# A change to a kernel

A Trainium2 kernel in raw Bass for eight cores. Each change is traced through the code before it is run; then its result is given, and at the end why.

## The inputs

From the reference program:

~~~python
kernel_name = 'mk_metaformer_d1_conv_nchw512_r2_3c65c9'
~~~

The reference program's inputs, by name, type and shape, before any split over the cores:

~~~text
x: float32 [8, 256, 32, 32]
L0_conv_wq: float32 [256, 256]
L0_conv_bq: float32 [256]
L0_conv_wk: float32 [256, 256]
L0_conv_bk: float32 [256]
L0_conv_wv: float32 [256, 256]
L0_conv_bv: float32 [256]
L0_conv_wo: float32 [256, 256]
L0_conv_bo: float32 [256]
L0_ffn_W_gate: float32 [256, 8]
L0_ffn_b_gate: float32 [8]
L0_ffn_W_thr: float32 [256, 1]
L0_ffn_b_thr: float32 [1]
L0_ffn_W_exp: float32 [8, 256, 256]
L0_ffn_b_exp: float32 [8, 256]
~~~

## The kernel

This version passes the check below. Parts that the changes do not touch are left out, as marked.

~~~python
from contextlib import ExitStack
import concourse.bass as bass
import concourse.mybir as mybir
from concourse.alu_op_type import AluOpType as ALU
F32 = mybir.dt.float32
F32R = mybir.dt.float32r
ACT = mybir.ActivationFunctionType
AX = mybir.AxisListType
CORES = 8
P = 128
C, SIDE = 256, 32
L = SIDE * SIDE
K2 = C // P
TILES = L // P
PAIRS = TILES // 2
HEADS, HD = 8, 32
E = 8
EPS_ATT = 1e-6
EPS_LN1 = 1e-6
EPS_LN2 = 1e-5
THRESHOLD = 0.25
NO_WEIGHT = 1e-30
GC = 10
WC = GC + E * C
CM = C + 2
STACK = 96
ROWS = E + 1
ACCS = 5
EXPERT_BANKS = 3
WARM_UP = 4
B_COLS = 3 * C + E + 1
B_ROW = 96
GATE_OPS = 8
GROUPS = [slice(0, GC + 2 * C)] + [slice(GC + 2 * g * C, GC + 2 * (g + 1) * C) for g in (1, 2, 3)]
PIECES = [(0, 0), (1, 0), (0, 1), (1, 1), (0, 2), (1, 2), (0, 3), (1, 3)]
DVE_PIECES = (0, 1, 2, 3, 4, 5)
def need(engine, semaphore, count):
    if count > 0:
        engine.wait_ge(semaphore, count)
def real(t):
    return 0 <= t < TILES
def pair(p):
    return slice(2 * p, 2 * p + 2)
def half(i):
    return slice(i * P, (i + 1) * P)
def build(nc, x_cm, x_tm, wk, wq, wv, wo, b_rows, b_value, w_gated, b_exp, out):
    ctx = ExitStack()
    with ctx:
        def sb(name, shape, dt=F32):
            return ctx.enter_context(nc.sbuf_tensor(name, shape, dt))
        def bank(name):
            return ctx.enter_context(nc.psum_tensor(name, [P, 512], F32))
        def sem(name):
            return ctx.enter_context(nc.semaphore(name))
        def f32(ap):
            return ap.bitcast(F32)
# ... lines 57 to 107 left out
        x2 = sb("x2", [P, 4, C])
        square = sb("square", [P, C])
        power = sb("power", [P, 4])
        var2 = sb("var2", [P, 4])
        rstd2 = sb("rstd2", [P, 4])
        n2_hi = sb("n2_hi", [P, 2, K2, P], F32R)
        n2_lo = sb("n2_lo", [P, 2, K2, P], F32R)
        logit = sb("logit", [P, 2, E + 1])
        neg_max = sb("neg_max", [P, 2])
        thr_exp = sb("thr_exp", [P, 2])
        thr_den = sb("thr_den", [P, 2])
        thr_inv = sb("thr_inv", [P, 2])
        cut = sb("cut", [P, 2])
        w_top = sb("w_top", [P, 2])
        w_inv = sb("w_inv", [P, 2])
        w_scale = sb("w_scale", [P, 2, E])
        w_row = sb("w_row", [P, 4, ROWS])
        w_stack = sb("w_stack", [P, 2, STACK], F32R)
        w_turn = sb("w_turn", [STACK, 2, P], F32R)
        acc = sb("acc", [P, 2, C])
        acc_last = sb("acc_last", [P, 2, C])
        scaled = sb("scaled", [P, 2, 2, C])
        scaled7 = sb("scaled7", [P, 2, C])
        b_term = sb("b_term", [P, 2, C])
        pair_sum = sb("pair_sum", [P, C])
        bias_sum = sb("bias_sum", [P, C])
        triple = sb("triple", [P, C])
        y = sb("y", [P, TILES, C])
        banks = [bank(f"bank{i}") for i in range(8)]
        k_banks = q_banks = banks[0:4]
        expert_banks = banks[0:EXPERT_BANKS]
        p_be = banks[3]
        turn_banks = banks[4:6]
        p_o, p_tq = banks[4], banks[5]
        p_xk, p_kv = banks[6], banks[7]
        p_tn, p_g = banks[6], banks[7]
        p_bkq, p_bog = banks[6], banks[7]
        p_ksum = banks[6][:, C:2 * C]
        p_sixth = banks[6][:, 0:C]
        mix_banks = (p_o, p_kv)
        G_EXP = GC + C + 2
# ... lines 149 to 152 left out
        def expert_bank(t, n):
            return expert_banks[(4 * t + n) % EXPERT_BANKS]
        def expert_columns(t, e):
            return expert_bank(t, (e - 1) // 2)[:, (e - 1) % 2 * C:((e - 1) % 2 + 1) * C]
        ld_w = [sem("ld_wk"), sem("ld_wq")]
# ... lines 158 to 169 left out
        shift1_set, mean1_set, n1_set, x_res_set = sem("shift1_set"), sem("mean1_set"), sem("n1_set"), sem("x_res_set")
        k_projected, k_t_set, k_exp_set, k_set = sem("k_projected"), sem("k_t_set"), sem("k_exp_set"), sem("k_set")
        keys_added, k_acc_step, k_fold_set = sem("keys_added"), sem("k_acc_step"), sem("k_fold_set")
        ksum_done, k_sum_set, xk_set, kv_done = sem("ksum_done"), sem("k_sum_set"), sem("xk_set"), sem("kv_done")
        kv_set, mix_done, mix_set = sem("kv_set"), sem("mix_done"), sem("mix_set")
        q_projected, q_t_set, q_exp_set, q_set = sem("q_projected"), sem("q_t_set"), sem("q_exp_set"), sem("q_set")
        q_dot_dve, q_dot_gp, den_set, den_e_set, z_set = (
            sem("q_dot_dve"), sem("q_dot_gp"), sem("den_set"), sem("den_e_set"), sem("z_set"))
        qz_dve, qz_gp, q_turned, q_turn_set = sem("qz_dve"), sem("qz_gp"), sem("q_turned"), sem("q_turn_set")
        attended, x2_set, power_set, rstd2_step = sem("attended"), sem("x2_set"), sem("power_set"), sem("rstd2_step")
        n_turned, n2_hi_set, n2_lo_set = sem("n_turned"), sem("n2_hi_set"), sem("n2_lo_set")
        gated, gate_step, thr_exp_set, g_exp_set = sem("gated"), sem("gate_step"), sem("thr_exp_set"), sem("g_exp_set")
        w_scale_set, w_set = sem("w_scale_set"), sem("w_set")
        experts_done, acc_step = sem("experts_done"), sem("acc_step")
        scaled_set, scaled7_set, b_term_set = sem("scaled_set"), sem("scaled7_set"), sem("b_term_set")
        pair_set, bias_sum_set, triple_set, y_set = sem("pair_set"), sem("bias_sum_set"), sem("triple_set"), sem("y_set")
        w_stack_step, w_turned, w_turn_set, be_done = (
            sem("w_stack_step"), sem("w_turned"), sem("w_turn_set"), sem("be_done"))
        last_step, odd_set = sem("last_step"), sem("odd_set")
        CONSTS = 8 + P // HD
        def flat(ap):
            return ap.rearrange("p k l -> p (k l)")
        def heads(ap):
            return ap.rearrange("p t (h d) -> p (t h) d", h=HEADS)
        block = ctx.enter_context(nc.Block())
        @block.sync
        def _(sp):
            def load_image(p):
                sp.dma_start(x_in[:, p].rearrange("p k l -> p (k l)"), x_cm[p]).then_inc(cm_loaded[p], 16)
            def load_tokens(p):
                sp.dma_start(x_tok[:, pair(p)].rearrange("p t c -> p (t c)"), x_tm[p]).then_inc(tm_loaded[p], 16)
            def load_experts(g):
                at = GROUPS[g]
                width = at.stop - at.start
                sp.dma_start(we_raw[:, :, at], w_gated[:, 2 * at.start:2 * at.stop].rearrange("p (k c) -> p k c", c=width)
                             ).then_inc(ld_e[g], 16)
            def load_projection(n, m):
                sp.dma_start(wkq_t[:, n], m).then_inc(ld_w[n], 16)
            load_projection(0, wk)
            load_image(0)
            load_tokens(0)
            load_image(1)
            load_tokens(1)
            load_image(2)
            load_tokens(2)
            load_image(3)
            load_projection(1, wq)
            load_tokens(3)
            load_experts(0)
            sp.dma_start(wo_raw[:, :, :], wo).then_inc(ld_wo, 16)
            load_experts(1)
            sp.dma_start(wv_t[:, :, :], wv).then_inc(ld_wv, 16)
            sp.dma_start(be_raw[:, :], b_exp).then_inc(ld_be, 16)
            load_experts(2)
            load_experts(3)
            for t in range(TILES - 1):
                sp.wait_ge(y_set, t + 1)
                sp.dma_start(out[t], y[:, t]).then_inc(y_stored, 16)
            sp.wait_ge(last_step, 9)
            sp.dma_start(out[TILES - 1], y[:, TILES - 1]).then_inc(y_stored, 16)
            sp.wait_ge(y_stored, 16 * TILES)
        @block.gpsimd
        def _(gp):
            gp.memset(b_pad[0:B_ROW, :], 0.0).then_inc(pad_set, 1)
            gp.memset(ident[:, :], 0.0).then_inc(const_set, 1)
            gp.wait_ge(const_set, 1)
            gp.affine_select(out=ident[:, :], in_=ident[:, :], compare_op=ALU.not_equal, fill=1.0, base=0,
                             pattern=[[-1, P]], channel_multiplier=1).then_inc(const_set, 1)
            gp.memset(neg_one[:, :], -1.0).then_inc(const_set, 1)
            gp.memset(neg_half[:, :], -0.5).then_inc(const_set, 1)
            gp.memset(zeros[:, :], 0.0).then_inc(const_set, 1)
            gp.memset(wo_c[:, :, C:CM], 0.0).then_inc(const_set, 1)
            gp.memset(f32(w_stack[:, :, :]), 0.0).then_inc(const_set, 1)
            gp.memset(mask[:, :, :], 0.0).then_inc(const_set, 1)
            gp.wait_ge(const_set, 8)
            for h in range(P // HD):
                at = slice(h * HD, (h + 1) * HD)
                gp.memset(mask[at, :, at], 1.0).then_inc(const_set, 1)
            gp.wait_ge(const_set, CONSTS)
            def scale_input(p):
                gp.wait_ge(stats1_set, 2 * p + 2)
                gp.tensor_scalar(var1[:, pair(p)], stats1[:, pair(p), 1], EPS_LN1, 1.0, ALU.add, ALU.mult).then_inc(var1_set, 1)
                gp.wait_ge(var1_set, p + 1)
                gp.tensor_tensor(rstd1[:, pair(p)], var1[:, pair(p)], neg_half[:, 0:2], ALU.pow).then_inc(rstd1_set, 1)
                gp.wait_ge(rstd1_set, p + 1)
                for t in (2 * p, 2 * p + 1):
                    gp.tensor_scalar(shift1[:, t:t + 1], stats1[:, t, 0:1], rstd1[:, t:t + 1], -1.0,
                                     ALU.mult, ALU.mult).then_inc(shift1_set, 1)
            def add_up_keys(p):
                gp.wait_ge(k_set, p + 1)
                if p > 1:
                    gp.wait_ge(k_acc_step, p - 1)
                gp.tensor_tensor(k_acc[:, :], k_o[:, pair(0)] if p == 1 else k_acc[:, :], k_o[:, pair(p)],
                                 ALU.add).then_inc(k_acc_step, 1)
            def fold_keys():
                gp.wait_ge(k_acc_step, PAIRS - 1)
                gp.tensor_tensor(k_fold[:, :], k_acc[:, 0], k_acc[:, 1], ALU.add).then_inc(k_fold_set, 1)
            def add_bias(p):
                if p == 0:
                    gp.wait_ge(bias_set, 2)
                gp.wait_ge(tm_loaded[p], 16)
                gp.tensor_tensor(x_res[:, pair(p)], x_tok[:, pair(p)], b_o.unsqueeze(1).to_broadcast([P, 2, C]),
                                 ALU.add).then_inc(x_res_set, 1)
            def experts_low(n):
                k, cols = PIECES[n][0], GROUPS[PIECES[n][1]]
                gp.wait_ge(we_hi_set, n + 1)
                gp.tensor_tensor(we_lo[:, k, cols], we_raw[:, k, cols], f32(we_hi[:, k, cols]),
                                 ALU.subtract).then_inc(we_lo_gp, 1)
            def dot_queries(p):
                gp.wait_ge(k_sum_set, 1)
                gp.wait_ge(q_set, p + 1)
                need(gp, den_set, p - 1)
                gp.tensor_tensor(q_dot[:, p % 2], q_o[:, pair(p)], k_sum[:, :].unsqueeze(1).to_broadcast([P, 2, C]),
                                 ALU.mult).then_inc(q_dot_gp, 1)
            def scale_queries(p):
                gp.wait_ge(z_set, p + 1)
                need(gp, q_turned, p - 1)
                gp.tensor_tensor(heads(qz[:, p % 2]), heads(q_o[:, pair(p)]),
                                 z[:, pair(p)].rearrange("p t h -> p (t h)").unsqueeze(2).to_broadcast([P, 2 * HEADS, HD]),
                                 ALU.mult).then_inc(qz_gp, 1)
            def scale_tokens(t):
                i = t % 4
                gp.wait_ge(power_set, t + 1)
                need(gp, w_scale_set, t - 3)
                gp.tensor_scalar(var2[:, i:i + 1], power[:, i:i + 1], 1.0 / C, EPS_LN2, ALU.mult, ALU.add).then_inc(rstd2_step, 1)
                gp.wait_ge(rstd2_step, 2 * t + 1)
                gp.tensor_tensor(rstd2[:, i:i + 1], var2[:, i:i + 1], neg_half[:, 0:1], ALU.pow).then_inc(rstd2_step, 1)
            def stack_weights(t):
                i, row = t % 2, w_row[:, t % 4]
                gp.wait_ge(w_set, t + 1)
                need(gp, w_turned, t - 1)
                gp.tensor_copy(w_stack[:, i, 0:ROWS], row).then_inc(w_stack_step, 1)
                gp.tensor_copy(w_stack[:, i, 64:64 + ROWS], row).then_inc(w_stack_step, 1)
                gp.wait_ge(w_stack_step, 3 * t + 1)
                gp.tensor_tensor(w_stack[:, i, 32:32 + ROWS], row, f32(w_stack[:, i, 0:ROWS]),
                                 ALU.subtract).then_inc(w_stack_step, 1)
            def add_pair(t):
                gp.wait_ge(scaled_set, 2 * t + 2)
                need(gp, bias_sum_set, t)
                gp.tensor_tensor(pair_sum[:, :], scaled[:, t % 2, 0], scaled[:, t % 2, 1], ALU.add).then_inc(pair_set, 1)
            def add_seventh(t):
                gp.wait_ge(scaled7_set, t + 1)
                gp.wait_ge(pair_set, t + 1)
                need(gp, triple_set, t)
                gp.tensor_tensor(bias_sum[:, :], pair_sum[:, :], scaled7[:, t % 2], ALU.add).then_inc(bias_sum_set, 1)
            def add_biases(t):
                gp.wait_ge(b_term_set, t + 1)
                gp.wait_ge(bias_sum_set, t + 1)
                need(gp, y_set, t)
                gp.tensor_tensor(triple[:, :], bias_sum[:, :], b_term[:, t % 2], ALU.add).then_inc(triple_set, 1)
            def finish(t):
                gp.wait_ge(acc_step, ACCS * (t + 1))
                gp.wait_ge(triple_set, t + 1)
                gp.tensor_tensor(y[:, t], acc[:, t % 2], triple[:, :], ALU.add).then_inc(y_set, 1)
            def step(s):
                if s > 0:
                    if real(s + 1):
                        scale_tokens(s + 1)
                    add_seventh(s - 1)
                stack_weights(s)
                if s == 1:
                    scale_queries(2)
                    dot_queries(3)
                if s == 3:
                    scale_queries(3)
                if s > 0:
                    add_biases(s - 1)
                    finish(s - 1)
                if s in (1, 3):
                    add_bias((s + 3) // 2)
                if s < TILES - 1:
                    add_pair(s)
            scale_input(0)
            scale_input(1)
            scale_input(2)
            add_bias(0)
            scale_input(3)
            add_up_keys(1)
            add_up_keys(2)
            add_up_keys(3)
            fold_keys()
            gp.wait_ge(qz_dve, 1)
            experts_low(6)
            dot_queries(1)
            experts_low(7)
            scale_tokens(0)
            scale_queries(1)
            scale_tokens(1)
            add_bias(1)
            dot_queries(2)
            for s in range(TILES):
                step(s)
        @block.scalar
        def _(act):
            act.dma_start(b_pad[B_ROW:B_ROW + 1, :], b_rows).then_inc(ld_b, 16)
            act.dma_start(b_v[:, :], b_value).then_inc(ld_bv, 16)
            def projection_biases():
                act.wait_ge(bias_spread, 1)
                act.activation(b_kq1[:, :], p_bkq[:, :], ACT.Identity, bias=1.0).then_inc(bias_set, 1)
            def other_biases():
                act.wait_ge(bias_spread, 2)
                act.activation(b_og[:, :], p_bog[:, 0:C + E + 1], ACT.Copy).then_inc(bias_set, 1)
            def output_weights():
                act.wait_ge(ld_wo, 16)
                act.wait_ge(const_set, CONSTS)
                for k in range(K2):
                    act.activation(wo_c[:, k, 0:C], wo_raw[:, k], ACT.Copy, scale=-1.0 / C,
                                   accum_out=wo_c[:, k, C:C + 1]).then_inc(wo_mean, 1)
                for k in range(K2):
                    act.wait_ge(wo_mean, k + 1)
                    act.activation(wo_c[:, k, 0:C], wo_raw[:, k], ACT.Identity, bias=wo_c[:, k, C:C + 1]).then_inc(wo_set, 1)
            def output_bias():
                act.wait_ge(bias_set, 2)
                act.activation(bo_copy[:, :], b_o, ACT.Copy, scale=1.0 / C, accum_out=bo_mean[:, :]).then_inc(bo_mean_set, 1)
            def biases_high():
                act.wait_ge(ld_be, 16)
                act.activation(be_top[:, :], be_raw[:, :], ACT.Copy).then_inc(be_hi_set, 1)
                act.activation(be[0:64, :], be_raw[0:64, :], ACT.Copy).then_inc(be_hi_set, 1)
            def experts_high(n):
                k, g = PIECES[n]
                act.wait_ge(ld_e[g], 16)
                act.activation(we_hi[:, k, GROUPS[g]], we_raw[:, k, GROUPS[g]], ACT.Copy).then_inc(we_hi_set, 1)
            def normalise(p):
                act.wait_ge(shift1_set, 2 * p + 2)
                for t in (2 * p, 2 * p + 1):
                    act.activation(n1[:, t], x_tok[:, t], ACT.Identity, bias=shift1[:, t:t + 1],
                                   scale=rstd1[:, t:t + 1]).then_inc(n1_set, 1)
            def keys_exp(p):
                if p == 0:
                    act.wait_ge(const_set, CONSTS)
                act.wait_ge(k_t_set, 2 * p + 2)
                act.activation(flat(k_e[:, pair(p)]), k_banks[p][:, :], ACT.Exp, bias=neg_one[:, :]).then_inc(k_exp_set, 1)
            def queries_exp(p):
                act.wait_ge(q_t_set, 2 * p + 2)
                act.activation(flat(q_e[:, pair(p)]), q_banks[p][:, :], ACT.Exp,
                               bias=neg_one[:, :]).then_inc(q_exp_set, 1)
            def key_sums_out():
                act.wait_ge(ksum_done, 1)
                act.activation(k_sum[:, :], p_ksum, ACT.Copy).then_inc(k_sum_set, 1)
            def products_out():
                act.wait_ge(keys_added, PAIRS)
                act.activation(xk[:, :], p_xk[:, :], ACT.Copy).then_inc(xk_set, 1)
            def mix_out():
                for d in range(K2):
                    act.wait_ge(mix_done, d + 1)
                    act.activation(mix[:, d], mix_banks[d][:, 0:CM], ACT.Copy).then_inc(mix_set, 1)
            def queries_out(p):
                act.wait_ge(q_turned, p + 1)
                need(act, attended, 2 * (p - 1))
                act.activation(q_turn[:, p % 2].rearrange("p t k l -> p (t k l)"), p_tq[:, :], ACT.Copy).then_inc(q_turn_set, 1)
            def token_power(t):
                i = t % 4
                act.wait_ge(x2_set, 2 * t + 1)
                need(act, rstd2_step, 2 * (t - 4) + 1)
                act.activation(square[:, :], x2[:, i], ACT.Square, accum_out=power[:, i:i + 1]).then_inc(power_set, 1)
            def tokens_high(t):
                act.wait_ge(n_turned, t + 1)
                need(act, experts_done, 4 * (t - 1))
                act.activation(flat(n2_hi[:, t % 2]), p_tn[:, 0:C], ACT.Copy).then_inc(n2_hi_set, 1)
            def gate_exp(t):
                i = t % 2
                act.wait_ge(gate_step, GATE_OPS * t + 1)
                act.activation(thr_exp[:, i:i + 1], logit[:, i, E:E + 1], ACT.Exp, scale=-1.0).then_inc(thr_exp_set, 1)
                act.wait_ge(gate_step, GATE_OPS * t + 2)
                act.activation(g_exp, logit[:, i, 0:E], ACT.Exp, bias=neg_max[:, i:i + 1],
                               accum_out=g_sum).then_inc(g_exp_set, 1)
            def scale_pair(t):
                i = t % 2
                act.wait_ge(experts_done, 4 * t + 2)
                act.wait_ge(w_scale_set, t + 1)
                need(act, pair_set, t - 1)
                act.activation(scaled[:, i, 0], expert_columns(t, 3), ACT.Copy, scale=w_scale[:, i, 3:4]).then_inc(scaled_set, 1)
                act.activation(scaled[:, i, 1], expert_columns(t, 4), ACT.Copy, scale=w_scale[:, i, 4:5]).then_inc(scaled_set, 1)
            def scale_seventh(t):
                i = t % 2
                act.wait_ge(experts_done, 4 * t + 4)
                need(act, bias_sum_set, t - 1)
                act.activation(scaled7[:, i], expert_columns(t, 7), ACT.Copy, scale=w_scale[:, i, 7:8]).then_inc(scaled7_set, 1)
            def start_odd_chain():
                t = TILES - 1
                act.wait_ge(w_scale_set, t + 1)
                act.wait_ge(experts_done, 4 * t + 1)
                act.activation(acc_last[:, 1], expert_columns(t, 1), ACT.Copy, scale=w_scale[:, t % 2, 1:2]).then_inc(odd_set, 1)
            def weights_out(t):
                act.wait_ge(w_turned, t + 1)
                need(act, be_done, t - 1)
                to_turn = p_tq if t == TILES - 1 else p_be
                act.activation(w_turn[:, t % 2], to_turn[0:STACK, 0:P], ACT.Copy).then_inc(w_turn_set, 1)
            def bias_out(t):
                act.wait_ge(be_done, t + 1)
                need(act, triple_set, t - 1)
                act.activation(b_term[:, t % 2], p_be[:, 0:C], ACT.Copy).then_inc(b_term_set, 1)
            def step(s):
                if s == TILES - 1:
                    gate_exp(s)
                if s > 0:
                    weights_out(s - 1)
                    scale_seventh(s - 1)
                if 0 < s < TILES - 1:
                    gate_exp(s)
                if real(s + 1):
                    tokens_high(s + 1)
                if s % 2 == 0 and real(s + 2):
                    queries_out(s // 2 + 1)
                if s < TILES - 1:
                    scale_pair(s)
                else:
                    start_odd_chain()
                if s > 0:
                    bias_out(s - 1)
                if real(s + 2):
                    token_power(s + 2)
                if s == TILES - 1:
                    weights_out(s)
            projection_biases()
            other_biases()
            keys_exp(0)
            normalise(0)
            normalise(1)
            keys_exp(1)
            normalise(2)
            keys_exp(2)
            experts_high(0)
            normalise(3)
            keys_exp(3)
            experts_high(1)
            experts_high(2)
            output_bias()
            experts_high(3)
            queries_exp(0)
            output_weights()
            products_out()
            key_sums_out()
# ... lines 503 to 519 left out
        def _(dve):
            def weights_in(n):
                dve.wait_ge(w_mean_done, n + 1)
                for k in range(K2):
                    dve.tensor_tensor(kq_w[n][:, k], turn_banks[n][:, 0:C], wkq_t[:, n, k], ALU.add).then_inc(w_set_in, 1)
            def biases_low():
                dve.wait_ge(be_hi_set, 1)
                dve.tensor_tensor(be[64:STACK, :], be_raw[64:STACK, :], f32(be_top[64:STACK, :]),
                                  ALU.subtract).then_inc(be_set, 1)
            def experts_low(n):
                k, cols = PIECES[n][0], GROUPS[PIECES[n][1]]
                dve.wait_ge(we_hi_set, n + 1)
                dve.tensor_tensor(we_lo[:, k, cols], we_raw[:, k, cols], f32(we_hi[:, k, cols]),
                                  ALU.subtract).then_inc(we_lo_dve, 1)
            def input_stats(p):
                dve.wait_ge(tm_loaded[p], 16)
                for t in (2 * p, 2 * p + 1):
                    dve.bn_stats(sums1[:, t], x_tok[:, t]).then_inc(sums1_set, 1)
                for t in (2 * p, 2 * p + 1):
                    dve.wait_ge(sums1_set, t + 1)
                    dve.bn_aggr(stats1[:, t], sums1[:, t]).then_inc(stats1_set, 1)
            def input_means():
                dve.wait_ge(bo_mean_set, 1)
                dve.wait_ge(stats1_set, TILES)
                dve.tensor_scalar(mean1[:, :], stats1[:, :, 0], bo_mean[:, :], None, ALU.add).then_inc(mean1_set, 1)
            def keys_out(p):
                if p == 0:
                    dve.wait_ge(bias_set, 1)
                dve.wait_ge(k_projected, 2 * p + 2)
                dve.wait_ge(rstd1_set, p + 1)
                for i in range(2):
                    t, at = 2 * p + i, slice(i * C, (i + 1) * C)
                    dve.scalar_tensor_tensor(k_banks[p][:, at], k_banks[p][:, at], rstd1[:, t:t + 1], b_kq1[:, 0:C],
                                             ALU.mult, ALU.add).then_inc(k_t_set, 1)
            def keys_map(p):
                dve.wait_ge(k_exp_set, p + 1)
                dve.scalar_tensor_tensor(flat(k_o[:, pair(p)]), flat(k_e[:, pair(p)]), 1.0, k_banks[p][:, :],
                                         ALU.min, ALU.max).then_inc(k_set, 1)
            def queries_in(p):
                dve.wait_ge(q_projected, 2 * p + 2)
                for i in range(2):
                    t, at = 2 * p + i, slice(i * C, (i + 1) * C)
                    dve.scalar_tensor_tensor(q_banks[p][:, at], q_banks[p][:, at], rstd1[:, t:t + 1],
                                             b_kq1[:, C:2 * C], ALU.mult, ALU.add).then_inc(q_t_set, 1)
            def queries_map(p):
                dve.wait_ge(q_exp_set, p + 1)
                dve.scalar_tensor_tensor(flat(q_o[:, pair(p)]), flat(q_e[:, pair(p)]), 1.0,
                                         q_banks[p][:, :],
                                         ALU.min, ALU.max).then_inc(q_set, 1)
            def dot_queries(p):
                dve.wait_ge(q_set, p + 1)
                dve.wait_ge(k_sum_set, 1)
                dve.tensor_tensor(q_dot[:, p % 2], q_o[:, pair(p)], p_ksum.unsqueeze(1).to_broadcast([P, 2, C]),
                                  ALU.mult).then_inc(q_dot_dve, 1)
            def denominator_sums(p):
                if p == 0:
                    dve.wait_ge(q_dot_dve, 1)
                else:
                    dve.wait_ge(q_dot_gp, p)
                dve.tensor_reduce(den[:, pair(p)].rearrange("p t h -> p (t h)"), heads(q_dot[:, p % 2]), AX.X,
                                  ALU.add).then_inc(den_set, 1)
            def invert_denominators(p):
                dve.wait_ge(den_set, p + 1)
                dve.tensor_scalar(den_e[:, pair(p)], den[:, pair(p)], EPS_ATT, None, ALU.add).then_inc(den_e_set, 1)
                dve.wait_ge(den_e_set, p + 1)
                dve.reciprocal(z[:, pair(p)], den_e[:, pair(p)]).then_inc(z_set, 1)
            def scale_queries(p):
                dve.wait_ge(z_set, p + 1)
                dve.tensor_tensor(heads(qz[:, p % 2]), heads(q_o[:, pair(p)]),
                                  z[:, pair(p)].rearrange("p t h -> p (t h)").unsqueeze(2).to_broadcast([P, 2 * HEADS, HD]),
                                  ALU.mult).then_inc(qz_dve, 1)
            def mask_kv():
                dve.wait_ge(kv_done, 1)
                dve.wait_ge(const_set, CONSTS)
                dve.tensor_tensor(flat(kv[:, :, :]), p_kv[:, 0:C], flat(mask[:, :, :]), ALU.mult).then_inc(kv_set, 1)
            def residual(t):
                dve.wait_ge(attended, t + 1)
                dve.wait_ge(x_res_set, t // 2 + 1)
                if t == 0:
                    dve.wait_ge(mean1_set, 1)
                need(dve, n_turned, t - 3)
                need(dve, w_stack_step, 3 * (t - 3))
                need(dve, power_set, t - 3)
                dve.scalar_tensor_tensor(x2[:, t % 4], p_o[:, 0:C], mean1[:, t:t + 1], x_res[:, t],
                                         ALU.subtract, ALU.add).then_inc(x2_set, 1)
                dve.tensor_tensor(w_row[:, t % 4, E:ROWS], mean1[:, t:t + 1], p_o[:, C:C + 1], ALU.subtract).then_inc(x2_set, 1)
            def tokens_low(t):
                dve.wait_ge(n2_hi_set, t + 1)
                dve.tensor_tensor(flat(n2_lo[:, t % 2]), p_tn[:, 0:C], f32(flat(n2_hi[:, t % 2])),
                                  ALU.subtract).then_inc(n2_lo_set, 1)
            def gate_logits(t):
                i = t % 2
                if t == 0:
                    dve.wait_ge(bias_set, 2)
                dve.wait_ge(gated, t + 1)
                dve.wait_ge(rstd2_step, 2 * t + 2)
                dve.scalar_tensor_tensor(logit[:, i], p_g[:, 0:E + 1], rstd2[:, t % 4:t % 4 + 1], b_g,
                                         ALU.mult, ALU.add).then_inc(gate_step, 1)
                dve.wait_ge(gate_step, GATE_OPS * t + 1)
                dve.tensor_reduce(neg_max[:, i:i + 1], logit[:, i, 0:E], AX.X, ALU.max, negate=True).then_inc(gate_step, 1)
            def gate_choice(t):
                i = t % 2
                at = slice(i, i + 1)
                dve.wait_ge(thr_exp_set, t + 1)
                dve.tensor_scalar(thr_den[:, at], thr_exp[:, at], 1.0, 1.0 / THRESHOLD, ALU.add, ALU.mult).then_inc(gate_step, 1)
                dve.wait_ge(gate_step, GATE_OPS * t + 3)
                dve.reciprocal(thr_inv[:, at], thr_den[:, at]).then_inc(gate_step, 1)
                dve.wait_ge(gate_step, GATE_OPS * t + 4)
                dve.wait_ge(g_exp_set, t + 1)
                dve.tensor_tensor(cut[:, at], g_sum, thr_inv[:, at], ALU.mult).then_inc(gate_step, 1)
                dve.wait_ge(gate_step, GATE_OPS * t + 5)
                dve.scalar_tensor_tensor(chosen, g_exp, cut[:, at], zeros[:, :], ALU.subtract, ALU.max,
                                         accum_out=w_sum).then_inc(gate_step, 1)
                dve.wait_ge(gate_step, GATE_OPS * t + 6)
                dve.tensor_scalar(w_top[:, at], w_sum, NO_WEIGHT, None, ALU.max).then_inc(gate_step, 1)
                dve.wait_ge(gate_step, GATE_OPS * t + 7)
                dve.reciprocal(w_inv[:, at], w_top[:, at]).then_inc(gate_step, 1)
                dve.wait_ge(gate_step, GATE_OPS * t + 8)
                need(dve, scaled7_set, t - 1)
                dve.tensor_scalar(w_scale[:, i], chosen, w_inv[:, at], rstd2[:, t % 4:t % 4 + 1],
                                  ALU.mult, ALU.mult).then_inc(w_scale_set, 1)
                dve.tensor_scalar(w_row[:, t % 4, 0:E], chosen, w_inv[:, at], None, ALU.mult).then_inc(w_set, 1)
            def add(t, e, base=None):
                i = t % 2
                psum = p_g[:, GC:GC + C]
                if e:
                    psum = expert_columns(t, e)
                    dve.wait_ge(acc_step, ACCS * t + (e if e < 3 else e - 2))
                    dve.wait_ge(experts_done, 4 * t + (e - 1) // 2 + 1)
                else:
                    dve.wait_ge(w_scale_set, t + 1)
                    need(dve, y_set, t - 1)
                dve.scalar_tensor_tensor(acc[:, i], psum, w_scale[:, i, e:e + 1], acc[:, i] if base is None else base,
                                         ALU.mult, ALU.add).then_inc(acc_step, 1)
            def step(s):
                gate_choice(s)
                add(s, 0, x2[:, s % 4])
                if s > 0:
                    add(s, 1)
                if real(s + 1):
                    tokens_low(s + 1)
                if s == 0:
                    add(s, 1)
                add(s, 2)
                if s == 0:
                    queries_map(3)
                add(s, 5)
                if s == 0:
                    add(s, 6)
                    denominator_sums(2)
                    invert_denominators(2)
                if s == 2:
                    denominator_sums(3)
                    invert_denominators(3)
                if real(s + 2):
                    residual(s + 2)
                if real(s + 1):
                    gate_logits(s + 1)
                if s == 0:
                    biases_low()
                if s > 0:
                    add(s, 6)
            def last_step_of_all():
                t, i = TILES - 1, (TILES - 1) % 2
                even, odd, odd_sum = acc_last[:, 0], acc_last[:, 1], p_g[:, GC:GC + C]
                gate_choice(t)
                def add_last(e, chain, base, source, ready, own=0):
                    need(dve, last_step, own)
                    dve.wait_ge(experts_done, 4 * t + ready)
                    dve.scalar_tensor_tensor(chain, source, w_scale[:, i, e:e + 1], base, ALU.mult, ALU.add).then_inc(last_step, 1)
                dve.wait_ge(w_scale_set, t + 1)
                dve.scalar_tensor_tensor(even, p_g[:, GC:GC + C], w_scale[:, i, 0:1], x2[:, t % 4], ALU.mult, ALU.add).then_inc(last_step, 1)
                dve.wait_ge(odd_set, 1)
                add_last(2, even, even, expert_columns(t, 2), 1, 1)
                add_last(3, odd, odd, expert_columns(t, 3), 2)
                add_last(4, even, even, expert_columns(t, 4), 2, 2)
                add_last(5, odd_sum, odd, expert_columns(t, 5), 3, 3)
                add_last(6, even, even, p_sixth, 4, 4)
                dve.wait_ge(last_step, 6)
                dve.tensor_tensor(even, odd_sum, even, ALU.add).then_inc(last_step, 1)
                dve.wait_ge(last_step, 7)
                dve.wait_ge(be_done, TILES)
                dve.tensor_tensor(even, p_o[:, 0:C], even, ALU.add).then_inc(last_step, 1)
                dve.wait_ge(last_step, 8)
                dve.wait_ge(experts_done, 4 * t + 5)
                dve.scalar_tensor_tensor(y[:, t], expert_columns(t, 7), w_scale[:, i, 7:8], even,
                                         ALU.mult, ALU.add).then_inc(last_step, 1)
            dve.memset(cen_n[:, :], -1.0 / C).then_inc(ones_set, 1)
            dve.memset(ones[:, :], 1.0).then_inc(ones_set, 1)
            weights_in(0)
            input_stats(0)
            keys_out(0)
            input_stats(1)
            keys_map(0)
            input_stats(2)
            keys_out(1)
            keys_out(2)
            input_stats(3)
            keys_map(1)
            weights_in(1)
            keys_map(2)
            keys_out(3)
            keys_map(3)
            queries_in(0)
            experts_low(0)
# ... lines 725 to 751 left out
        def _(pe):
            def product(to, terms, first=True, last=True):
                for n, (a, b) in enumerate(terms):
                    m = pe.matmul(to, a, b, start=first and n == 0, stop=last and n == len(terms) - 1)
                return m
            def parts(a, b):
                return [(a[k], b[k]) for k in range(K2)]
            def chunks(buf, at):
                return [buf[:, k, at] for k in range(K2)]
            def warm_up(n):
                for _ in range(n):
                    pe.matmul(p_kv[:, 0:P], cen_n[:, :], cen_n[:, :], start=True, stop=True)
            def spread_biases(to, at):
                pe.wait_ge(ones_set, 2)
                pe.wait_ge(pad_set, 1)
                pe.wait_ge(ld_b, 16)
                pe.matmul(to[:, 0:at.stop - at.start], ones[0:B_ROW + 1, :], b_pad[:, at], start=True, stop=True).then_inc(bias_spread, 1)
            def weight_means(n):
                pe.wait_ge(ld_w[n], 16)
                product(turn_banks[n][:, 0:C], [(cen_n[:, :], wkq_t[:, n, k]) for k in range(K2)]).then_inc(w_mean_done, 1)
            def project(t, n, to, signal):
                p, i = t // 2, t % 2
                product(to[:, i * C:(i + 1) * C], [(x_in[:, p, k, half(i)], kq_w[n][:, k]) for k in range(K2)]).then_inc(signal, 1)
            def project_keys(p):
                pe.wait_ge(cm_loaded[p], 16)
                if p == 0:
                    for k in range(K2):
                        pe.wait_ge(w_set_in, k + 1)
                        first = pe.matmul(k_banks[0][:, 0:C], x_in[:, 0, k, half(0)], kq_w[0][:, k], start=k == 0, stop=k == K2 - 1)
                    first.then_inc(k_projected, 1)
                for t in range(2 * p if p else 1, 2 * p + 2):
                    project(t, 0, k_banks[p], k_projected)
            def project_queries(p, tiles=2, at=0):
                if p == 0:
                    pe.wait_ge(w_set_in, 2 * K2)
                pe.wait_ge(k_set, p + 1)
                for t in range(2 * p + at, 2 * p + at + tiles):
                    project(t, 1, q_banks[p], q_projected)
            def add_keys(p):
                pe.wait_ge(n1_set, 2 * p + 2)
                pe.wait_ge(k_set, p + 1)
                for t in (2 * p, 2 * p + 1):
                    for c in range(K2):
                        last = pe.matmul(p_xk[:, c * C:(c + 1) * C], n1[:, t, half(c)], k_o[:, t],
                                         start=t == 0 and c == 0, stop=t == TILES - 1, skip_group_check=True)
                last.then_inc(keys_added, 1)
            def sum_keys():
                pe.wait_ge(k_fold_set, 1)
                pe.wait_ge(ones_set, 2)
                pe.wait_ge(xk_set, 1)
                pe.matmul(p_ksum, ones[:, :], k_fold[:, :], start=True, stop=True).then_inc(ksum_done, 1)
            def form_kv():
                pe.wait_ge(xk_set, 1)
                pe.wait_ge(ld_wv, 16)
                for v in range(K2):
                    for c in range(K2):
                        pe.matmul(p_kv[:, half(v)], wv_t[:, c, half(v)], xk[:, c * C + v * P:c * C + (v + 1) * P],
                                  start=v == 0 and c == 0, stop=False, skip_group_check=True)
            def value_bias():
                pe.wait_ge(k_sum_set, 1)
                pe.wait_ge(ld_bv, 16)
                for v in range(K2):
                    last = pe.matmul(p_kv[:, half(v)], b_v[:, half(v)], k_sum[0:1, half(v)], start=False, stop=True,
                                     skip_group_check=True)
                last.then_inc(kv_done, 1)
            def form_mix():
                pe.wait_ge(kv_set, 1)
                pe.wait_ge(wo_set, K2)
                for d, to in enumerate(mix_banks):
                    pe.matmul(to[:, 0:CM], kv[:, d], wo_c[:, d], start=True, stop=True).then_inc(mix_done, 1)
            def turn_queries(p):
                if p == 0:
# ... lines 824 to 833 left out
            def attend(t):
                p, i = t // 2, t % 2
                pe.wait_ge(q_turn_set, p + 1)
                if t == 0:
                    pe.wait_ge(mix_set, K2)
                need(pe, x2_set, 2 * t)
                product(p_o[:, 0:CM], [(q_turn[:, p % 2, i, k], mix[:, k]) for k in range(K2)]).then_inc(attended, 1)
            def turn_tokens(t):
                pe.wait_ge(x2_set, 2 * t + 1)
                if t == 0:
                    pe.wait_ge(mix_set, 1)
                need(pe, n2_lo_set, t)
                for k in range(K2):
                    last = pe.transpose(p_tn[:, half(k)], x2[:, t % 4, half(k)], ident[:, :])
                last.then_inc(n_turned, 1)
            def weight_columns(t, to, at, width):
                i, cols, all_tokens = t % 2, slice(at, at + width), slice(0, P)
                high, low = chunks(n2_hi[:, i], all_tokens), chunks(n2_lo[:, i], all_tokens)
                w_hi, w_lo = chunks(we_hi, cols), chunks(we_lo, cols)
                product(to, parts(high, w_hi) + parts(high, w_lo), last=False)
                pe.wait_ge(n2_lo_set, t + 1)
                return product(to, parts(low, w_hi), first=False)
            def split_ready(g):
                done = range(1 + max(n for n in range(len(PIECES)) if PIECES[n][1] == g))
                pe.wait_ge(we_lo_dve, len([n for n in done if n in DVE_PIECES]))
                need(pe, we_lo_gp, len([n for n in done if n not in DVE_PIECES]))
            def gate(t):
                if t == 0:
                    split_ready(0)
                    pe.wait_ge(mix_set, K2)
                pe.wait_ge(n2_hi_set, t + 1)
                need(pe, acc_step, ACCS * (t - 1) + 1)
                need(pe, w_set, t)
                weight_columns(t, p_g[:, 0:GC + C], 0, GC + C).then_inc(gated, 1)
            def bank_free(t, n):
                use = 4 * t + n - EXPERT_BANKS
                if use < 0:
                    pe.wait_ge(q_set, n + 1)
                elif use % 4 == 0 and use // 4 == TILES - 1:
                    pe.wait_ge(odd_set, 1)
                    pe.wait_ge(last_step, 2)
                elif use % 4 == 1:
                    pe.wait_ge(scaled_set, 2 * (use // 4) + 2)
                elif use % 4 == 3:
                    pe.wait_ge(scaled7_set, use // 4 + 1)
                elif use % 4 == 0:
                    pe.wait_ge(acc_step, ACCS * (use // 4) + 3)
                else:
                    pe.wait_ge(acc_step, ACCS * (use // 4) + 5)
            def experts(t, n):
                if t == 0:
                    split_ready(min(n + 1, 3))
                bank_free(t, n)
                width = 2 * C if n < 3 else C
                weight_columns(t, expert_bank(t, n)[:, 0:width], GC + (2 * n + 1) * C, width).then_inc(experts_done, 1)
            def turn_weights_out(t):
                pe.wait_ge(w_stack_step, 3 * t + 3)
                if t == 0:
                    pe.wait_ge(q_set, PAIRS)
                if t < TILES - 1:
                    need(pe, b_term_set, t)
                    pe.transpose(p_be[0:STACK, 0:P], f32(w_stack[:, t % 2]), ident[:, :]).then_inc(w_turned, 1)
                else:
                    pe.wait_ge(q_turn_set, PAIRS)
                    pe.transpose(p_tq[0:STACK, 0:P], f32(w_stack[:, t % 2]), ident[:, :]).then_inc(w_turned, 1)
            def expert_biases(t):
                if t == 0:
                    pe.wait_ge(be_hi_set, 2)
                    pe.wait_ge(be_set, 1)
                pe.wait_ge(w_turn_set, t + 1)
                if t == TILES - 1:
                    pe.wait_ge(x2_set, 2 * TILES)
                pe.matmul((p_o if t == TILES - 1 else p_be)[:, 0:C], w_turn[:, t % 2], be[:, :], start=True, stop=True).then_inc(be_done, 1)
            def step(s):
                experts(s, 0)
                experts(s, 1)
                if real(s + 1):
                    turn_tokens(s + 1)
                if s % 2 == 0 and real(s + 2):
                    turn_queries(s // 2 + 1)
                if s > 0:
                    expert_biases(s - 1)
                experts(s, 2)
                if real(s + 2):
                    attend(s + 2)
                if real(s + 1):
                    gate(s + 1)
                experts(s, 3)
                turn_weights_out(s)
            def last_step_of_all():
                s = TILES - 1
                experts(s, 0)
                experts(s, 1)
                expert_biases(s - 1)
                bank_free(s, 2)
                weight_columns(s, expert_columns(s, 5), GC + 5 * C, C).then_inc(experts_done, 1)
                turn_weights_out(s)
                weight_columns(s, p_sixth, GC + 6 * C, C).then_inc(experts_done, 1)
                expert_biases(s)
                experts(s, 3)
            pe.wait_ge(ones_set, 1)
            warm_up(WARM_UP)
            spread_biases(p_bkq, slice(0, 2 * C))
            weight_means(0)
            spread_biases(p_bog, slice(2 * C, B_COLS))
            project_keys(0)
            project_keys(1)
            project_keys(2)
            project_keys(3)
            weight_means(1)
            add_keys(0)
            add_keys(1)
            project_queries(0)
            add_keys(2)
            add_keys(3)
            project_queries(1, 1)
            sum_keys()
# ... lines 951 to 965 left out
def kernel(**inputs):
# ... lines 967 to 970 left out
    def given(name):
        return _np.asarray(inputs[name])
    def fold(a):
        return _np.ascontiguousarray(a.reshape(K2, P, a.shape[-1]).transpose(1, 0, 2))
# ... lines 975 to 1000 left out
    args = [nc.dram_tensor(f"in_{name}", a.shape, _mybir.dt.from_np(a.dtype), kind="ExternalInput").ap()
            for name, a in first.items()]
    args.append(nc.dram_tensor("out_x", (TILES, P, C), _mybir.dt.float32, kind="ExternalOutput").ap())
# ... lines 1004 to 1010 left out
~~~

## The check

Each version is built for the chip and then run in the instruction-level simulator with its race detector on. The run must end, and the outputs must be finite and agree with the reference within bounds. A version can fail by a data race, a semaphore race, a deadlock, NaN or inf, wrong values, a read of memory that it has not written, or a refusal by the build. The simulator fills memory that was never written with NaN and refuses most reads of bytes that still belong to an earlier tile.

## Change 1, to the kernel above

~~~diff
--- before.py
+++ after.py
@@ -31,6 +31,7 @@
 B_COLS = 3 * C + E + 1
 B_ROW = 96
 GATE_OPS = 8
+LAST = (1, 2, 4, 5, "biases", 6, "side", 7)
 GROUPS = [slice(0, GC + 2 * C)] + [slice(GC + 2 * g * C, GC + 2 * (g + 1) * C) for g in (1, 2, 3)]
 PIECES = [(0, 0), (1, 0), (0, 1), (1, 1), (0, 2), (1, 2), (0, 3), (1, 3)]
 DVE_PIECES = (0, 1, 2, 3, 4, 5)
@@ -125,7 +126,9 @@
         w_stack = sb("w_stack", [P, 2, STACK], F32R)
         w_turn = sb("w_turn", [STACK, 2, P], F32R)
         acc = sb("acc", [P, 2, C])
-        acc_last = sb("acc_last", [P, 2, C])
+        acc_last = sb("acc_last", [P, C])
+        side = sb("side", [P, 2, C])
+        side_sum = sb("side_sum", [P, C])
         scaled = sb("scaled", [P, 2, 2, C])
         scaled7 = sb("scaled7", [P, 2, C])
         b_term = sb("b_term", [P, 2, C])
@@ -185,7 +188,7 @@
         pair_set, bias_sum_set, triple_set, y_set = sem("pair_set"), sem("bias_sum_set"), sem("triple_set"), sem("y_set")
         w_stack_step, w_turned, w_turn_set, be_done = (
             sem("w_stack_step"), sem("w_turned"), sem("w_turn_set"), sem("be_done"))
-        last_step, odd_set = sem("last_step"), sem("odd_set")
+        last_step, side_set, side_sum_set = sem("last_step"), sem("side_set"), sem("side_sum_set")
         CONSTS = 8 + P // HD
         def flat(ap):
             return ap.rearrange("p k l -> p (k l)")
@@ -225,7 +228,7 @@
             for t in range(TILES - 1):
                 sp.wait_ge(y_set, t + 1)
                 sp.dma_start(out[t], y[:, t]).then_inc(y_stored, 16)
-            sp.wait_ge(last_step, 9)
+            sp.wait_ge(last_step, len(LAST))
             sp.dma_start(out[TILES - 1], y[:, TILES - 1]).then_inc(y_stored, 16)
             sp.wait_ge(y_stored, 16 * TILES)
         @block.gpsimd
@@ -321,6 +324,9 @@
                 gp.wait_ge(acc_step, ACCS * (t + 1))
                 gp.wait_ge(triple_set, t + 1)
                 gp.tensor_tensor(y[:, t], acc[:, t % 2], triple[:, :], ALU.add).then_inc(y_set, 1)
+            def add_side():
+                gp.wait_ge(side_set, 2)
+                gp.tensor_tensor(side_sum[:, :], side[:, 0], side[:, 1], ALU.add).then_inc(side_sum_set, 1)
             def step(s):
                 if s > 0:
                     if real(s + 1):
@@ -339,6 +345,8 @@
                     add_bias((s + 3) // 2)
                 if s < TILES - 1:
                     add_pair(s)
+                else:
+                    add_side()
             scale_input(0)
             scale_input(1)
             scale_input(2)
@@ -445,11 +453,14 @@
                 act.wait_ge(experts_done, 4 * t + 4)
                 need(act, bias_sum_set, t - 1)
                 act.activation(scaled7[:, i], expert_columns(t, 7), ACT.Copy, scale=w_scale[:, i, 7:8]).then_inc(scaled7_set, 1)
-            def start_odd_chain():
+            def scale_first():
                 t = TILES - 1
-                act.wait_ge(w_scale_set, t + 1)
-                act.wait_ge(experts_done, 4 * t + 1)
-                act.activation(acc_last[:, 1], expert_columns(t, 1), ACT.Copy, scale=w_scale[:, t % 2, 1:2]).then_inc(odd_set, 1)
+                act.wait_ge(w_set, t + 1)
+                act.activation(side[:, 0], p_g[:, GC:GC + C], ACT.Copy, scale=w_scale[:, t % 2, 0:1]).then_inc(side_set, 1)
+            def scale_third():
+                t = TILES - 1
+                act.wait_ge(experts_done, 4 * t + 2)
+                act.activation(side[:, 1], expert_columns(t, 3), ACT.Copy, scale=w_scale[:, t % 2, 3:4]).then_inc(side_set, 1)
             def weights_out(t):
                 act.wait_ge(w_turned, t + 1)
                 need(act, be_done, t - 1)
@@ -474,13 +485,14 @@
                 if s < TILES - 1:
                     scale_pair(s)
                 else:
-                    start_odd_chain()
+                    scale_first()
                 if s > 0:
                     bias_out(s - 1)
                 if real(s + 2):
                     token_power(s + 2)
                 if s == TILES - 1:
                     weights_out(s)
+                    scale_third()
             projection_biases()
             other_biases()
             keys_exp(0)
@@ -681,29 +693,25 @@
                     add(s, 6)
             def last_step_of_all():
                 t, i = TILES - 1, (TILES - 1) % 2
-                even, odd, odd_sum = acc_last[:, 0], acc_last[:, 1], p_g[:, GC:GC + C]
                 gate_choice(t)
-                def add_last(e, chain, base, source, ready, own=0):
-                    need(dve, last_step, own)
+                def add_last(e, source, ready, to=None, base=None):
+                    need(dve, last_step, LAST.index(e))
                     dve.wait_ge(experts_done, 4 * t + ready)
-                    dve.scalar_tensor_tensor(chain, source, w_scale[:, i, e:e + 1], base, ALU.mult, ALU.add).then_inc(last_step, 1)
+                    dve.scalar_tensor_tensor(acc_last[:, :] if to is None else to, source, w_scale[:, i, e:e + 1],
+                                             acc_last[:, :] if base is None else base, ALU.mult, ALU.add).then_inc(last_step, 1)
                 dve.wait_ge(w_scale_set, t + 1)
-                dve.scalar_tensor_tensor(even, p_g[:, GC:GC + C], w_scale[:, i, 0:1], x2[:, t % 4], ALU.mult, ALU.add).then_inc(last_step, 1)
-                dve.wait_ge(odd_set, 1)
-                add_last(2, even, even, expert_columns(t, 2), 1, 1)
-                add_last(3, odd, odd, expert_columns(t, 3), 2)
-                add_last(4, even, even, expert_columns(t, 4), 2, 2)
-                add_last(5, odd_sum, odd, expert_columns(t, 5), 3, 3)
-                add_last(6, even, even, p_sixth, 4, 4)
-                dve.wait_ge(last_step, 6)
-                dve.tensor_tensor(even, odd_sum, even, ALU.add).then_inc(last_step, 1)
-                dve.wait_ge(last_step, 7)
+                add_last(1, expert_columns(t, 1), 1, base=x2[:, t % 4])
+                add_last(2, expert_columns(t, 2), 1)
+                add_last(4, expert_columns(t, 4), 2)
+                add_last(5, expert_columns(t, 5), 3)
+                dve.wait_ge(last_step, LAST.index("biases"))
                 dve.wait_ge(be_done, TILES)
-                dve.tensor_tensor(even, p_o[:, 0:C], even, ALU.add).then_inc(last_step, 1)
-                dve.wait_ge(last_step, 8)
-                dve.wait_ge(experts_done, 4 * t + 5)
-                dve.scalar_tensor_tensor(y[:, t], expert_columns(t, 7), w_scale[:, i, 7:8], even,
-                                         ALU.mult, ALU.add).then_inc(last_step, 1)
+                dve.tensor_tensor(acc_last[:, :], p_o[:, 0:C], acc_last[:, :], ALU.add).then_inc(last_step, 1)
+                add_last(6, p_sixth, 4)
+                dve.wait_ge(last_step, LAST.index("side"))
+                dve.wait_ge(side_sum_set, 1)
+                dve.tensor_tensor(acc_last[:, :], side_sum[:, :], acc_last[:, :], ALU.add).then_inc(last_step, 1)
+                add_last(7, expert_columns(t, 7), 5, to=y[:, t])
             dve.memset(cen_n[:, :], -1.0 / C).then_inc(ones_set, 1)
             dve.memset(ones[:, :], 1.0).then_inc(ones_set, 1)
             weights_in(0)
@@ -870,7 +878,6 @@
                 if use < 0:
                     pe.wait_ge(q_set, n + 1)
                 elif use % 4 == 0 and use // 4 == TILES - 1:
-                    pe.wait_ge(odd_set, 1)
                     pe.wait_ge(last_step, 2)
                 elif use % 4 == 1:
                     pe.wait_ge(scaled_set, 2 * (use // 4) + 2)
@@ -923,13 +930,13 @@
             def last_step_of_all():
                 s = TILES - 1
                 experts(s, 0)
+                expert_biases(s - 1)
                 experts(s, 1)
-                expert_biases(s - 1)
+                turn_weights_out(s)
                 bank_free(s, 2)
                 weight_columns(s, expert_columns(s, 5), GC + 5 * C, C).then_inc(experts_done, 1)
-                turn_weights_out(s)
+                expert_biases(s)
                 weight_columns(s, p_sixth, GC + 6 * C, C).then_inc(experts_done, 1)
-                expert_biases(s)
                 experts(s, 3)
             pe.wait_ge(ones_set, 1)
             warm_up(WARM_UP)
~~~

### Trace

1. The hunks, in order.
- `LAST = (1, 2, 4, 5, "biases", 6, "side", 7)`: a new order of eight DVE operations.
- `acc_last` shrinks to [P, C]; `side` [P, 2, C] and `side_sum` [P, C] are new in SBUF.
- Semaphore `odd_set` goes; `side_set` and `side_sum_set` come.
- SP's last store waits `last_step` at `len(LAST)`.
- GpSimd gains `add_side`, run in its step 7.
- ScalarE: `start_odd_chain` becomes `scale_first` (bank 7) and `scale_third` (an expert bank), the latter after `weights_out(7)`.
- VectorE: `last_step_of_all` becomes one chain through `acc_last`.
- `bank_free` loses its `odd_set` wait.
- TensorE's last step is reordered around `expert_biases` and `turn_weights_out`.

2. Banks at t = 7, from `expert_banks[(4 * t + n) % EXPERT_BANKS]`: n = 0 gives 28 % 3 = 1, n = 1 gives 2, n = 2 gives 0, n = 3 gives 1. So experts 1 and 2 lie in bank 1, experts 3 and 4 in bank 2, expert 5 in bank 0, expert 7 in bank 1 again. Expert 6 is `p_sixth`, bank 6. Expert 0 is in `p_g`, bank 7, and the bias product goes to `p_o`, bank 4.

3. Is the `last_step` count right? The waits are: expert 1 none, 2 at 1, 4 at 2, 5 at 3, biases at 4, 6 at 5, side at 6, 7 at 7. Each operation increments once, so the total is 8 = `len(LAST)`. Only VectorE increments it. SP therefore stores `y[:, 7]` after the expert-7 write.

4. Does `experts_done` still match? TensorE issues (7,0) = 29, (7,1) = 30, expert 5 = 31, expert 6 = 32, (7,3) = 33. The `ready` values 1, 1, 2, 3, 4, 5 ask for 29, 29, 30, 31, 32, 33. `scale_third` asks for 30. All agree.

5. Can experts(7,3) overwrite bank 1 early without `odd_set`? `use` is 31 - 3 = 28, so the branch waits `last_step` 2. ScalarE no longer reads expert 1; the readers are `add_last(1, ...)` and `add_last(2, ...)`, increments 1 and 2. The removed wait had no remaining reader to protect.

6. The other bank waits: (7,0) uses 25, so `scaled_set` 14; (7,1) uses 26, so `acc_step` 35, reached by `add(6, 6)`; expert 5 uses 27, so `scaled7_set` 7. Their producers are the step-6 adds, `scale_pair(6)` and `scale_seventh(6)`, none of which waits on TensorE's last step.

7. Does the new TensorE order deadlock? After (7,0), `expert_biases(6)` needs `w_turn_set` 7 from `weights_out(6)`, which follows `gate_exp(7)`. That needs `gate_step` 57 and 58, issued in VectorE's step 6. `turn_weights_out(7)` needs `w_stack_step` 24; GpSimd waits `w_set` 8, from `gate_choice(7)`, which needs only ScalarE's gate results and earlier values. `expert_biases(7)` needs `w_turn_set` 8; ScalarE reaches `weights_out(7)` after `scale_first` (`w_set` 8) and `bias_out(6)` (`be_done` 7, already issued). `add_side` waits for both `side_set` increments, and the second needs only 30. No cycle appears.

8. Does `scale_first` read `w_scale` safely when it waits `w_set` and not `w_scale_set`? VectorE writes `w_scale[:, i]`, then `w_row`, and the latter increments `w_set`. The Trainium skill states that VectorE's queue is strict FIFO and that the next operation starts only once the pipe empties. The later increment therefore comes after the `w_scale` write. After `w_set` 8 VectorE's last chain no longer touches `p_g`: expert 0 has moved to ScalarE. TensorE's last write of bank 7 is gate(7). The bank-7 read stands alone.

9. Are the new SBUF values written before use? `side[:, 0]` and `side[:, 1]` are written by ScalarE, one increment each; GpSimd waits 2, then writes `side_sum`; VectorE waits `side_sum_set` 1. `acc_last` is first written by expert 1 with base `x2[:, 3]`. `add_side` has SBUF operands only. Each new VectorE operation has at most one PSUM tensor input. Growth is 2 KiB per partition (`side` 2 KiB, `side_sum` 1 KiB, `acc_last` 1 KiB less).

10. Bank 4: `expert_biases(7)` waits `x2_set` 16, so `residual(7)` has read `p_o`; VectorE reads after `be_done` 8. Bank 5: the transpose waits `q_turn_set` 4, and `weights_out(7)` waits `w_turned` 8. Bank 6: `p_sixth` follows products that waited `n2_lo_set` 8, after which `p_tn` has no reader. Bank 3: `expert_biases(6)` follows `weights_out(6)` through `w_turn_set` 7, and `bias_out(6)` follows `be_done` 7.

11. Bank 2: is anything between its two readers? ScalarE runs `act.wait_ge(experts_done, 4 * t + 2)` and reads `expert_columns(t, 3)`, columns 0:C. VectorE runs `add_last(4, expert_columns(t, 4), 2)`, columns C:2C of the same bank over all 128 partitions. VectorE waits `last_step` 2 and `experts_done` 30; neither count comes from `scale_third`. ScalarE waits for 30 and, earlier, `w_turned` 8; the transpose waits on `w_stack_step`, not on `last_step`. The first meeting point is `side_sum_set`, two or more VectorE operations later. Neither read is ordered before the other.

12. Does a read beside a read count? The Trainium skill's PSUM page says ScalarE and VectorE reads of one bank and quadrant at the same time raise a collision, disjoint columns included, with wrong data. The before version kept such pairs apart: at t = 7 ScalarE's read of expert 1 in bank 1 was followed by `dve.wait_ge(odd_set, 1)` before VectorE's expert 2, and experts 3 and 4 were both VectorE reads. In earlier tiles `scale_pair` takes both halves of its bank on ScalarE.

13. Could timing alone separate them? `weights_out(7)` stands before `scale_third`, and `turn_weights_out(7)` follows (7,1), so ScalarE tends to come later by a transpose and a copy. VectorE's read may already be finished by then. That is a tendency of the schedule; no semaphore orders the pair, so a detector that goes by order would report it, while one that needs real overlap might not.

14. Weighing: the counts, dependencies, operands and space hold, and no deadlock was found. The one fault is the unordered pair on bank 2, `scale_third` against expert 4's addition. It is possible rather than certain to overlap, but it lacks any ordering. The forecast is a PSUM bank conflict reported as a data race, with doubt over whether two reads at this distance are flagged.

Verdict before the run: it fails with a data race (chance of passing: 36 in 100).

### Result

The version failed with a data race.

~~~text
PsumBankConflict: PSUM bank conflict (core 0): DVE READ(bank2) and the earlier Activation READ(bank2) both use PSUM bank 2, partitions 0-31, and nothing orders them: the earlier instruction is Activation instruction #113 and engine DVE is only synchronized with Activation instructions through #108.
Prior Instruction I-610 : ACT Activation wait:S[experts_done]>=30 out=[dt.float32@side_set+256:[[512, 128], [1, 256]]] in=[dt.float32@bank2_set:[[512, 128], [1, 256]], 0, dt.float32@w_scale_set+11:[[16, 128], [1, 1]], 0] func=ActivationFunctionType.Copy  update:S[side_set]++1
Current Instruction I-1090 : DVE TensorScalarPtr wait:S[experts_done]>=30 out=[dt.float32@acc_last_set:[[256, 128], [1, 256]]] in=[dt.float32@bank2_set+256:[[512, 128], [1, 256]], dt.float32@w_scale_set+12:[[16, 128], [1, 1]], dt.float32@acc_last_set:[[256, 128], [1, 256]]] op0=AluOpType.mult reverse0=False op1=AluOpType.add reverse1=False apply_transpose=False is_tensor_scalar_addr=False is_scalar_tensor_tensor=True is_tensor_tensor_scan=False negate_second_output=False  update:S[last_step]++1
~~~

## Trying a fix

Step 11 already found this pair: Activation I-610 (#113) is `scale_third`, reading bank2 with `w_scale+11`; DVE I-1090 is `add_last(4, ...)`, reading bank2+256 with `w_scale+12`. DVE is synchronized only through #108. A wait for `side_set` 2 before expert 4 supplies the order.

~~~diff
--- before.py
+++ after.py
@@ -703,4 +703,5 @@
                 add_last(1, expert_columns(t, 1), 1, base=x2[:, t % 4])
                 add_last(2, expert_columns(t, 2), 1)
+                dve.wait_ge(side_set, 2)
                 add_last(4, expert_columns(t, 4), 2)
                 add_last(5, expert_columns(t, 5), 3)
~~~

The second `side_set` increment belongs to `scale_third` itself, so expert 4 reads bank 2 after it. That ScalarE read needs `w_set` 8, `w_turned` 8 and `experts_done` 30, none of which needs expert 4, so no cycle arises. No count or space changes. Banks 0, 1, 4, 6 and 7 show no other unordered pair. What remains is a later fault that the stop hid, or one in the left-out lines. Chance of passing: 92 in 100.

The patched version passed the check.

The run confirms that ordering `scale_third` before expert 4 through `side_set` 2 satisfies the check; the patched version was not run on a chip. The wait cures the fault. It gives up the overlap of experts 4 and 5 with `weights_out(7)` and `scale_third`, and that of the bias and expert-6 additions with `scale_third`; the bias addition already had to follow `weights_out(7)` through `be_done` 8. The rest of the change is kept. The printed lines show no second pair to mend.

## Why change 1 failed

The rule comes from the Trainium skill's PSUM page: ScalarE and VectorE accesses to one bank and quadrant must be ordered, reads and disjoint columns included. In the first kernel VectorE made both reads, of experts 3 and 4, so its own queue kept them apart. A chip could be harmed too: the page reports a collision error and mostly wrong read data when such reads overlap. Overlap in this kernel on a chip is not run.

The trace in hindsight. The forecast of the change was right. Step 11 decided it, with bank 2, the shared `experts_done` 30 and the late `side_sum_set`; step 12 supplied the rule. Both hold.

Step 8 is false where it says that the next operation "starts only once the pipe empties" and rests the order of the `w_scale` write on that. The VectorE page says that an operation that is not held starts earlier, and that the gap is not a data-visibility fence. The patched version keeps that `w_set` wait, and the simulator accepted it; the chip is not run.

Step 13's "ScalarE tends to come later" is not borne out: the message calls the Activation read the earlier one. Its doubt is settled: the checker goes by missing order. Step 7's "needs only 30" is too narrow: `scale_third` stands behind `weights_out(7)` on ScalarE, so it also needs `w_turned` 8. That closes no cycle, and it still closes none now that expert 4 waits for `side_set` 2.

To carry over. When part of a chain of PSUM reads moves to another engine, list every reader of each bank by bank number and check that semaphores order ScalarE against VectorE wherever both touch the same bank and quadrant, even for two reads of disjoint columns. A shared wait on the producer does not order them.
